# A change to a kernel

A Trainium2 kernel in raw Bass. Each change is traced through the code before it is run; then its result is given, and at the end why.

## The inputs

From the reference program:

~~~python
kernel_name = 'mk_flamingo_gated_d2_seqx_r8_1e4a97'
~~~

The reference program's inputs, by name, type and shape:

~~~text
x: float32 [16, 256, 128]
ctx_1024: float32 [16, 64, 128]
mask_BxS2_if1: int32 [16, 64]
mask_BxS2_ik0: int32 [16, 64]
g_xattn: float32 [2]
g_ffn: float32 [2]
L0_xattn_Wq: float32 [128, 128]
L0_xattn_Wk: float32 [128, 128]
L0_xattn_Wv: float32 [128, 128]
L0_xattn_Wo: float32 [128, 128]
L0_ffn_wqkv: float32 [2, 128, 1536]
L0_ffn_q_scale: float32 [2, 64]
L0_ffn_k_scale: float32 [2, 64]
L0_ffn_wo: float32 [2, 512, 128]
L0_ffn_ln_g: float32 [2, 128]
L0_ffn_ln_b: float32 [2, 128]
L0_ffn_w1: float32 [2, 128, 682]
L0_ffn_b1: float32 [2, 682]
L0_ffn_w2: float32 [2, 341, 128]
L0_ffn_b2: float32 [2, 128]
L1_xattn_Wq: float32 [128, 128]
L1_xattn_bq: float32 [128]
L1_xattn_Wk: float32 [128, 128]
L1_xattn_bk: float32 [128]
L1_xattn_Wv: float32 [128, 128]
L1_xattn_bv: float32 [128]
L1_xattn_Wfc: float32 [128, 128]
L1_xattn_bfc: float32 [128]
L1_ffn_router_w: float32 [8, 128]
L1_ffn_w1: float32 [128, 1536]
L1_ffn_w2: float32 [1536, 128]
~~~

## The kernel

This version passes the check below. Parts that the changes do not touch are left out, as marked.

~~~python
from contextlib import ExitStack
import numpy as np
import concourse.bass as bass
from concourse import mybir
F32 = mybir.dt.float32
F32R = mybir.dt.float32r
BF16 = mybir.dt.bfloat16
I32 = mybir.dt.int32
U32 = mybir.dt.uint32
ALU = mybir.AluOpType
ACT = mybir.ActivationFunctionType
AX_X = mybir.AxisListType.X
P = 128
D = 128
B, S, SC = 16, 256, 64
T = B * S // P
UPS = S // P
XH, XD = 16, 8
XP = XH // 2
HALF = D // 2
LH, LD, WIN = 8, 64, 64
LP = LH // 2
INNER = LH * LD
# ... lines 24 to 26 left out
EW = [128] * 4 + [256] * 4
E = len(EW)
CH = sum(EW) // P
UNROLL = 4
# ... lines 31 to 50 left out
def constants():
# ... lines 52 to 54 left out
    own = (p[:, None] % HALF // XD == np.arange(XH // 2)[None, :]).astype(f)
# ... lines 56 to 79 left out
def after(eng, sem, count):
    if count > 0:
        eng.wait_ge(sem, count)
def settle(eng, totals):
    for sem, count in totals:
        eng.wait_ge(sem, count)
class Shared:
    def __init__(self, nc, a, out, ctx):
        self.nc, self.a, self.out, self.ctx = nc, a, out, ctx
        def sb(name, cols, dt=F32, rows=P):
            return ctx.enter_context(nc.sbuf_tensor(name, [rows, cols], dt))
# ... lines 91 to 94 left out
        self.ident = c32[:, 0:P]
        o, nt = P, UPS * 2 * LD
        self.own, self.own_pad = c32[:, o:o + XH // 2], c32[:, o + XH // 2:o + XH]
# ... lines 98 to 115 left out
        self.kT = [sb(f"kT{l}", 2 * B * SC, F32R) for l in range(2)]
        self.vall = [sb(f"vall{l}", B * D) for l in range(2)]
# ... lines 118 to 125 left out
        self.w1, self.w2, self.rw = sb("w1", CH * P), sb("w2", CH * D), sb("rw", E)
        self.s_aw, self.s_mw, self.s_ew = (ctx.enter_context(nc.semaphore(i)) for i in ("aw", "mw", "ew"))
        self.n_aw, self.n_mw = 16 * 8, 16 * 13
    def sem(self, name):
        return self.ctx.enter_context(self.nc.semaphore(name))
def tok(t, n):
    return t[:, D * n:D * n + D]
# ... lines 133 to 142 left out
class Phase:
# ... lines 144 to 146 left out
    def sb(self, label, cols, dt=F32, rows=P):
        return self.mem.enter_context(self.g.nc.sbuf_tensor(f"{self.name}_{label}", [rows, cols], dt))
    def many(self, label, n, cols, dt=F32):
        return [self.sb(f"{label}{i}", cols, dt) for i in range(n)]
    def bank(self, label, at, n=1):
        with ExitStack() as mem:
            if at:
                mem.enter_context(self.g.nc.psum_tensor(f"{self.name}_{label}_below", [P, 512 * at], F32))
            return mem.enter_context(self.g.nc.psum_tensor(f"{self.name}_{label}", [P, 512 * n], F32))
    def take(self, pe, l, label):
        for sem, count in self.taken[l][label]:
            pe.wait_ge(sem, count)
# ... lines 159 to 187 left out
class Norm:
    def __init__(self, g, name):
        self.g = g
        self.s_st, self.s_rs, self.s_nm = (g.sem(f"{name}_{i}") for i in ("stats", "rstd", "norm"))
    def stats(self, v, k, t, src):
        after(v, self.s_nm, k - 1)
        v.bn_stats(t[:, 0:6], src).then_inc(self.s_st, 1)
        v.wait_ge(self.s_st, 2 * k + 1)
        v.bn_aggr(t[:, 6:8], t[:, 0:6]).then_inc(self.s_st, 1)
    def rstd(self, g, k, t):
        g.wait_ge(self.s_st, 2 * k + 2)
        after(g, self.s_nm, k - 1)
        g.tensor_scalar(t[:, 8:9], t[:, 7:8], 1e-5, None, ALU.add).then_inc(self.s_rs, 1)
        g.wait_ge(self.s_rs, 2 * k + 1)
        g.tensor_tensor(t[:, 9:10], t[:, 8:9], self.g.neg_half, ALU.pow).then_inc(self.s_rs, 1)
    def norm(self, v, k, t, dst, src):
        v.wait_ge(self.s_rs, 2 * k + 2)
        v.tensor_scalar(dst, src, t[:, 6:7], t[:, 9:10], ALU.subtract, ALU.mult).then_inc(self.s_nm, 1)
class Setup(Phase):
# ... lines 207 to 234 left out
    def sync(self, sp, l, s):
        g, a = self.g, self.g.a
        if s == -3:
# ... lines 238 to 245 left out
            for i in range(2):
                sp.dma_start(self.maskci[SC * i:SC * i + SC, :], a["mask0T"]).then_inc(self.s_mc, 16)
# ... lines 248 to 263 left out
    def product_k(self, pe, l, i):
        for j in range(2):
            at = slice(512 * j, 512 * j + 512)
# ... lines 267 to 309 left out
    def scalar(self, act, l, s):
# ... lines 311 to 314 left out
        if s in (3, 4):
            for q in (2 * s - 6, 2 * s - 5):
                act.wait_ge(self.s_vq, q + 1)
                act.activation(g.vall[1][:, 512 * q:512 * q + 512], self.ps_v1[q], ACT.Copy).then_inc(self.s_v1, 1)
# ... lines 319 to 325 left out
    def small_parts(self, v, l, i):
# ... lines 327 to 331 left out
        else:
            v.tensor_tensor(low, src, low, ALU.subtract).then_inc(self.s_kl, 1)
    def masked_v(self, v, q):
        g = self.g
        v.wait_ge(self.s_vp, q + 1)
        v.tensor_tensor(g.vall[0][:, 512 * q:512 * q + 512].rearrange("p (b d) -> p b d", d=D),
                        self.ps_v0[q].rearrange("p (b d) -> p b d", d=D),
                        self.maskw[:, 4 * q:4 * q + 4].unsqueeze(2).broadcast_to([P, 4, D]), ALU.mult).then_inc(self.s_ve, 1)
    def vector(self, v, l, s):
        g = self.g
        if s == -3:
# ... lines 343 to 346 left out
            for rows, to, at in ((slice(SC, P), slice(0, B), slice(0, B)), (slice(0, SC), slice(1, B), slice(0, B - 1)),
                                 (slice(0, SC), slice(0, 1), slice(B - 1, B))):
                v.tensor_scalar(self.maskw[rows, to], self.maskci[rows, at], 0.0, None, ALU.not_equal).then_inc(self.s_md, 1)
# ... lines 350 to 364 left out
    def pad_row(self, v, l):
        row = slice(HALF, HALF + 1)
        for i in range(2):
            v.tensor_scalar(self.g.kTm[row, B * SC * i:B * SC * i + B * SC], self.g.mask1[row, :] if l else self.maski[0][row, :], 0.0,
                            -1e10 * XD ** 0.5 if l else PADDED, ALU.is_equal, ALU.mult).then_inc(self.s_mk, 1)
    def gpsimd(self, p, l, s):
# ... lines 371 to 375 left out
        c, wait = divmod(s - 2 * T - 8, 3)
        if 0 <= c < 8 and not wait:
            at, keys = slice(512 * (c % 4), 512 * (c % 4) + 512), slice(512 * (c % 2), 512 * (c % 2) + 512)
# ... lines 379 to 382 left out
            if c < 4:
                k = g.kT[1][:, at]
                p.tensor_tensor(k, k, g.mask1[:, keys], ALU.mult).then_inc(self.s_km, 1)
            else:
                p.tensor_copy(g.kTm[0:HALF, at], g.kT[1][0:HALF, at]).then_inc(self.s_km, 1)
        if s == 4:
            p.wait_ge(self.s_rest, 32)
            p.tensor_copy(g.c16[:, :], self.c16f[:, :]).then_inc(self.s_c16, 1)
LAG = 8
class Cross(Phase):
    def __init__(self, g):
# ... lines 394 to 402 stand in the diff
        self.vpair = self.many("vpair", 2, XP * 32)
        self.e, self.eT = self.many("e", 2, XH * SC), self.many("eT", 2, XH * SC)
        self.od = self.many("od", 2, 2 * P)
        self.on, self.onT = self.many("on", 2, D), self.many("onT", 2, D)
        self.st, self.stat = self.many("st", 4, 32), self.many("stat", 2, 2 * XH)
        self.banks = []
        for l, (s, t, x, q, o, w) in enumerate(((0, 2, 4, 5, 6, 7), (4, 2, 6, 7, 0, 1))):
            self.banks.append([self.bank(f"ps_s{l}", s, 2), self.bank(f"ps_t{l}", t, 2), self.bank(f"ps_x{l}", x),
                               self.bank(f"ps_q{l}", q), self.bank(f"ps_o{l}", o), self.bank(f"ps_w{l}", w)])
# ... lines 412 to 417 left out
            load_mlp_weights(sp, self.g, 0)
    def tensor(self, pe, l, s):
        g = self.g
        ps_s, ps_t, ps_x, ps_q, ps_o, ps_w = self.banks[l]
        n = s - 3
        if 0 <= n < T:
            k, b = T * l + n, n // 2
            pe.wait_ge(self.s_qc, k + 1)
# ... lines 426 to 437 stand in the diff
        n = s - 2
        if 0 <= n < T:
            k = T * l + n
            pe.wait_ge(self.s_hc, k + 1)
            after(pe, self.s_qc, k)
            after(pe, self.s_qr, k)
            if n == 0:
                self.take(pe, l, "q")
                pe.wait_ge(self.setup.s_wq[l], 32)
            for i in range(2):
                m = pe.matmul(ps_q[:, P * i:P * i + P], g.wq[l][:, P * i:P * i + P], self.hT[n % 2][:, :], start=True, stop=True)
            m.then_inc(self.s_q, 1)
        n = s - 6
        if 0 <= n < T:
            k = T * l + n
            pe.wait_ge(self.s_on, 2 * k + 2)
            after(pe, self.s_up, k)
            if n == 0:
                self.take(pe, l, "w")
            pe.transpose(ps_w[:, P:2 * P], self.on[n % 2][:, :], g.ident).then_inc(self.s_nt, 1)
        n = s - 5
        if 0 <= n < T:
# ... lines 460 to 463 left out
            if n == 0:
                self.take(pe, l, "o")
            for pair in range(XP):
                r, j = divmod(pair, 4)
# ... lines 468 to 471 left out
        if 0 <= n < T:
# ... lines 473 to 475 left out
            if n == 0:
                self.take(pe, l, "t")
            for i in range(XP):
                m = pe.transpose(ps_t[:, P * i:P * i + P], self.e[n % 2][:, P * i:P * i + P], g.ident)
            m.then_inc(self.s_t, 1)
# ... lines 481 to 488 left out
        if 0 <= n < T:
            k = T * l + n
            pe.wait_ge(self.s_nc, k + 1)
# ... lines 492 to 495 left out
        if 0 <= n < T:
            k = T * l + n
            pe.wait_ge(self.s_hn, k + 1)
# ... lines 499 to 502 left out
            pe.transpose(ps_x[:, 0:P], self.h[n % 2][:, :], g.ident).then_inc(self.s_h, 1)
    def scalar(self, act, l, s):
        g = self.g
        _, ps_t, ps_x, ps_q, ps_o, ps_w = self.banks[l]
        if s == -3:
            act.wait_ge(self.setup.s_tri, 16)
            for t in self.qlm:
                act.activation(t[HALF:P, :].rearrange("p (i t) -> p i t", i=2),
                               g.tri[HALF:P, :].unsqueeze(1).broadcast_to([HALF, 2, P]), ACT.Copy).then_inc(self.s_cr, 1)
            for t in self.khm:
                act.activation(t[HALF:P, :].rearrange("p (h k) -> p h k", k=SC),
                               g.causal[HALF:P, :].unsqueeze(1).broadcast_to([HALF, XH, SC]), ACT.Copy).then_inc(self.s_cr, 1)
        n = s - 1
        if 0 <= n < T:
            k, t = T * l + n, self.st[n % 4]
            act.wait_ge(self.s_rs, self.rooted(l, n))
            after(act, self.s_h, k - 1)
            act.activation(self.h[n % 2][:, :], tok(g.x, n), ACT.Identity, bias=t[:, 20:21], scale=t[:, 18:19]).then_inc(self.s_hn, 1)
        m = n - LAG
        if not l and 0 <= m < T:
            t = self.st[n % 4]
            act.wait_ge(self.s_rs, self.rooted(0, n))
            act.activation(tok(g.y, m), tok(g.x, m), ACT.Identity, bias=t[:, 21:22], scale=t[:, 19:20]).then_inc(self.s_yn, 1)
        n = s - 5
        if 0 <= n < T:
            k = T * l + n
            act.wait_ge(self.s_t, k + 1)
            after(act, self.s_o, k - 1)
            act.activation(self.eT[n % 2][:, :], ps_t[:, :], ACT.Copy).then_inc(self.s_tc, 1)
        n = s - 2
        if 0 <= n < T:
            k = T * l + n
            act.wait_ge(self.s_h, k + 1)
            after(act, self.s_q, k - 1)
            act.activation(self.hT[n % 2][:, :], ps_x[:, 0:P], ACT.Copy).then_inc(self.s_hc, 1)
        n = s - 4
        if 0 <= n < T:
            act.wait_ge(self.s_sm, 2 * (T * l + n) + 2)
            act.activation(self.e[n % 2][:, :], self.e[n % 2][:, :], ACT.Exp, scale=XD ** -0.5).then_inc(self.s_e, 1)
        n = s - 2
        if 0 <= n < T:
# ... lines 544 to 548 left out
            for i in range(2 if l else 1):
                at = slice(P * i, P * i + P) if l else slice(0, 2 * P)
                q = act.activation(self.qhh[n % 2][:, at], ps_q[:, at], ACT.Identity, bias=g.bq[:, i:i + 1] if l else 0.0)
            q.then_inc(self.s_qc, 1)
        n = s - 6
        if 0 <= n < T:
            k = T * l + n
            act.wait_ge(self.s_nt, k + 1)
            after(act, self.s_w, k - 1)
            act.activation(self.onT[n % 2][:, :], ps_w[:, P:2 * P], ACT.Identity, bias=g.bvc if l else 0.0).then_inc(self.s_nc, 1)
        n = s - 5
        if 0 <= n < T:
# ... lines 561 to 563 left out
            act.activation(self.od[n % 2][:, :], ps_o[:, 0:2 * P], ACT.Copy).then_inc(self.s_oc, 1)
    def vector(self, v, l, s):
        g = self.g
        ps_s, _, _, ps_q, ps_o, ps_w = self.banks[l]
        if s == -3 and l:
            v.wait_ge(self.s_kb, T)
            self.setup.pad_row(v, 1)
        n = s - 4
        if 0 <= n < T:
# ... lines 573 to 580 stand in the diff
        if 0 <= n < T:
            k = T * l + n
            v.wait_ge(self.s_ot, k + 1)
            v.reciprocal(inv, o4[:, :, 16:18]).then_inc(self.s_on, 1)
        if 0 <= s - 7 < T:
            m = s - 7
            v.wait_ge(self.s_w, T * l + m + 1)
            if m == 0:
                v.wait_ge(self.setup.s_tanh, 1)
            if l:
                v.wait_ge(self.s_xb, m + 2)
            v.scalar_tensor_tensor(out=tok(g.x, m), in0=ps_w[:, 0:D], scalar=g.tg[:, l:l + 1], in1=tok(g.x, m),
                                   op0=ALU.mult, op1=ALU.add).then_inc(self.s_up, 1)
        if 0 <= n < T:
            k = T * l + n
            after(v, self.s_nt, k - 1)
            v.wait_ge(self.s_on, 2 * k + 1)
            v.tensor_tensor(self.on[n % 2][:, :].rearrange("p (r e d) -> p r e d", e=2, d=XD),
                            o4[:, :, 0:16].rearrange("p r (e d) -> p r e d", e=2),
                            inv.unsqueeze(3).broadcast_to([P, XP, 2, XD]), ALU.mult).then_inc(self.s_on, 1)
        n = s
        if 0 <= n < T:
            k, t = T * l + n, self.st[n % 4]
            if l:
                v.wait_ge(self.mlp.s_up, n + 1)
            elif n in self.setup.x_parts:
                v.wait_ge(self.setup.s_x[self.setup.x_parts.index(n)], 16)
            after(v, self.s_hn, k - 3)
            v.bn_stats(t[:, 0:6], tok(g.x, n)).then_inc(self.s_ln, 1)
            v.wait_ge(self.s_ln, 2 * k + 1)
            v.bn_aggr(t[:, 12:14], t[:, 0:6]).then_inc(self.s_ln, 1)
        n = s - 7
        if not l and 0 <= n < T:
            t = self.st[(n + LAG) % 4]
            v.wait_ge(self.s_up, n + 1)
            after(v, self.s_yn, n - 3)
            v.bn_stats(t[:, 6:12], tok(g.x, n)).then_inc(self.s_ly, 1)
            v.wait_ge(self.s_ly, 2 * n + 1)
            v.bn_aggr(t[:, 14:16], t[:, 6:12]).then_inc(self.s_ly, 1)
        n = s - 3
        if 0 <= n < T:
            k = T * l + n
            v.wait_ge(self.s_s, k + 1)
            v.tensor_reduce(self.stat[n % 2][:, 0:XH], ps_s[:, :].rearrange("p (h k) -> p h k", k=SC), AX_X, ALU.max, negate=True)\
                .then_inc(self.s_sm, 1)
        n = s - 2
        if 0 <= n < T:
# ... lines 628 to 630 left out
            up = slice(0, HALF)
            if l:
                for i in range(2):
                    at = slice(P * i, P * i + P)
# ... lines 635 to 639 left out
    def roots(self, p, l, n):
        t, lo, hi = self.st[n % 4], 0 if n < T else 1, 2 if not l and n >= LAG else 1
        k = self.rooted(l, n) - 3
        both = t[:, 12:16].rearrange("p (a b) -> p a b", b=2)
        if n < T:
            p.wait_ge(self.s_ln, 2 * (T * l + n) + 2)
            after(p, self.s_hn, T * l + n - 3)
        if hi == 2:
            p.wait_ge(self.s_ly, 2 * (n - LAG) + 2)
            after(p, self.s_yn, n - LAG - 3)
        p.tensor_scalar(t[:, 16 + lo:16 + hi], both[:, lo:hi, 1], 1e-5, None, ALU.add).then_inc(self.s_rs, 1)
        p.wait_ge(self.s_rs, k + 1)
        p.tensor_tensor(t[:, 18 + lo:18 + hi], t[:, 16 + lo:16 + hi], self.g.neg_half.broadcast_to([P, hi - lo]), ALU.pow)\
            .then_inc(self.s_rs, 1)
        p.wait_ge(self.s_rs, k + 2)
        for i in range(lo, hi):
            m = p.tensor_scalar(t[:, 20 + i:21 + i], t[:, 12 + 2 * i:13 + 2 * i], t[:, 18 + i:19 + i], -1.0, ALU.mult, ALU.mult)
        m.then_inc(self.s_rs, 1)
    def gpsimd(self, p, l, s):
        g = self.g
        if s == -3:
# ... lines 661 to 663 left out
            if l:
                for t in self.vpair:
                    p.tensor_copy(t[:, :].rearrange("p (r c) -> p r c", c=32)[:, :, 16:18],
                                  g.halves.unsqueeze(1).broadcast_to([P, XP, 2])).then_inc(self.s_z, 1)
# ... lines 668 to 671 left out
        if l and s == -3:
            p.wait_ge(self.setup.s_wo[1], 32)
            p.wait_ge(self.setup.s_tanh, 1)
            p.tensor_scalar(g.bfc[:, :], g.bfc[:, :], g.tg[:, 1:2], None, ALU.mult).then_inc(self.s_xb, 1)
        n = s - 4
        if l and 0 <= n < T:
            p.wait_ge(self.s_xb, n + 1)
            p.wait_ge(self.s_hn, T + n + 1)
            p.tensor_tensor(tok(g.x, n), tok(g.x, n), g.bfc[:, :], ALU.add).then_inc(self.s_xb, 1)
        n = s - 3
        if 0 <= n < T and n % 2 == 0:
# ... lines 683 to 695 left out
            if not l:
                p.tensor_tensor(self.vpair[b % 2][:, :].rearrange("p (r c) -> p r c", c=32)[:, :, 16:18],
                                g.halves.unsqueeze(1).broadcast_to([P, XP, 2]),
                                g.maskc[:, b:b + 1].unsqueeze(2).broadcast_to([P, XP, 2]), ALU.mult).then_inc(self.s_vb, 1)
        n = s - 1
        if 0 <= n < T:
            k, b = T * l + n, n // 2
            blk, keys, own, rows = ((self.khm, g.kTm, g.own_pad, HALF + 1), (self.khl, g.kT[l], g.own, P))[n % 2]
# ... lines 704 to 729 left out
class Local(Phase):
    def __init__(self, g):
        super().__init__(g, "a")
        self.mem = g.ctx
        self.s_tab, self.s_z, self.s_h, self.s_hc, self.s_vc, self.s_t, self.s_kc, self.s_s, self.s_en, self.s_et, self.s_o, \
            self.s_oc, self.s_y, self.s_yc, self.s_qk, self.s_v, self.s_sq, self.s_r, self.s_ss, self.s_n, self.s_hr, \
            self.s_wh, self.s_wr, self.s_nq, self.s_qc, self.s_mx, self.s_e, self.s_ec = (g.sem(f"a_{i}") for i in (
                "tab", "z", "h", "hc", "vc", "t", "kc", "s", "en", "et", "o", "oc", "y", "yc", "qk", "v", "sq", "r", "ss", "n",
                "hr", "wh", "wr", "nq", "qc", "mx", "e", "ec"))
        self.s_d, self.s_vx = [g.sem(f"a_d{i}") for i in range(UNROLL)], [g.sem(f"a_vx{i}") for i in range(2)]
        nt = UPS * 2 * LD
        self.rtab = self.sb("rtab", 2 * nt)
        self.h = self.many("h", UNROLL, D)
        self.hT, self.hTr = self.many("hT", UNROLL, D, F32R), self.many("hTr", UNROLL, D, F32R)
        self.wqh, self.wqr = self.sb("wqh", 3 * INNER, F32R), self.sb("wqr", 3 * INNER, F32R)
        self.sq = self.sb("sq", 2 * INNER)
        self.rot, self.rot2 = self.many("rot", 2, 2 * INNER), self.sb("rot2", 2 * INNER)
        self.stat = self.many("stat", UNROLL, 64)
# ... lines 748 to 781 left out
    def scores(self, pe, ps_s, pair, e, x, u, b):
        rows, at = slice(LD * e, LD * e + LD), P * (LP * e + pair)
        ky = self.kTr[b % 2][rows, S * pair:S * pair + S].rearrange("p (w k) -> p w k", k=WIN)
        own, other = local_keys(2 * u + x)
# ... lines 786 to 793 left out
    def tensor(self, pe, l, s):
        g = self.g
        ps_qk, ps_t, ps_a, ps_b, ps_s = self.banks[l]
# ... lines 797 to 871 left out
        if 0 <= n < T:
# ... lines 873 to 878 left out
            for pair in range(LP):
                for x in range(2):
                    vv = self.vx[b % 2] if 2 * u + x == 2 else self.vt[n % UNROLL]
                    for e in range(2):
                        at = P * (LP * e + pair) + WIN * x
# ... lines 884 to 902 left out
    def scalar(self, act, l, s):
        g = self.g
        ps_qk, ps_t, ps_a, ps_b, ps_s = self.banks[l]
# ... lines 906 to 938 left out
        if 0 <= n < T:
            k, stat = T * l + n, self.stat[n % UNROLL]
# ... lines 941 to 959 left out
    def rotate(self, v, ps_qk, n, k, i):
        nt, at, u = UPS * 2 * LD, slice(INNER * i, INNER * i + INNER), n % 2
# ... lines 962 to 969 left out
    def vector(self, v, l, s):
        g = self.g
        ps_qk, ps_t, ps_a, ps_b, ps_s = self.banks[l]
        nt = UPS * 2 * LD
# ... lines 974 to 987 left out
        if 0 <= n < T:
            k, stat = T * l + n, self.stat[n % UNROLL]
# ... lines 990 to 1003 left out
        if 0 <= n < T:
            k, stat = T * l + n, self.stat[n % UNROLL]
# ... lines 1006 to 1046 left out
        if 0 <= n < T:
            k, r = T * l + n, self.rot[n % 2][:, 0:INNER]
            v.wait_ge(self.s_r, 4 * k + 2)
            v.tensor_tensor(r, r, self.rot2[:, 0:INNER], ALU.add).then_inc(self.s_nq, 1)
# ... lines 1051 to 1054 left out
    def gpsimd(self, p, l, s):
# ... lines 1056 to 1068 left out
        if 0 <= n < T:
# ... lines 1070 to 1075 left out
            p.tensor_tensor(t[:, 48:64], t[:, 32:48], g.neg_half.broadcast_to([P, 16]), ALU.pow).then_inc(self.s_n, 1)
            p.wait_ge(self.s_r, 4 * k + 4)
            p.tensor_tensor(r, r, self.rot2[:, INNER:], ALU.add).then_inc(self.s_n, 1)
        n = s - 2
        if 0 <= n < T:
# ... lines 1081 to 1083 left out
            p.tensor_tensor(r, r, t[:, 56:64].unsqueeze(2).broadcast_to([P, LH, LD]), ALU.mult).then_inc(self.s_n, 1)
class Mlp(Phase):
    def __init__(self, g):
        super().__init__(g, "f")
        self.mem = g.ctx
        self.s_z, self.s_t, self.s_hc, self.s_g, self.s_a, self.s_y, self.s_yc, self.s_gl, self.s_ac, self.s_up = (
            g.sem(f"f_{i}") for i in ("z", "t", "hc", "g", "a", "y", "yc", "gl", "ac", "up"))
        self.s_d = [g.sem(f"f_d{i}") for i in range(UNROLL)]
        self.ln = Norm(g, "f_ln")
        self.h, self.hn, self.hT = self.many("h", UNROLL, D), self.many("hn", 2, D), self.many("hT", 2, D)
        self.st = self.many("st", 2, 16)
# ... lines 1095 to 1108 left out
    def tensor(self, pe, l, s):
        g = self.g
        ps_x, ps_g, ps_a, ps_y = self.banks[l]
# ... lines 1112 to 1114 left out
        if 0 <= n < T:
            k, u = T * l + n, n % 2
            pe.wait_ge(self.ln.s_nm, k + 1)
# ... lines 1118 to 1120 left out
            pe.transpose(ps_x[u][:, 0:P], self.hn[u][:, :], g.ident).then_inc(self.s_t, 1)
        n = s - 7
        if 0 <= n < T:
# ... lines 1124 to 1132 left out
            m.then_inc(self.s_y, 1)
        n = s - 5
        if 0 <= n < T:
            k, u = T * l + n, n % 2
            pe.wait_ge(self.s_hc, k + 1)
# ... lines 1138 to 1151 left out
    def scalar(self, act, l, s):
        g = self.g
        ps_x, ps_g, ps_a, ps_y = self.banks[l]
        if s == 0:
            act.wait_ge(g.s_mw, g.n_mw * (l + 1))
        if s == 14 and not l:
            act.wait_ge(self.local.s_y, T)
# ... lines 1159 to 1163 left out
        if 0 <= n < T:
            k, u = T * l + n, n % 2
            act.wait_ge(self.s_t, k + 1)
            after(act, self.s_g, k - 1)
            after(act, self.s_a, k - 1)
            act.activation(self.hT[u][:, :], ps_x[u][:, 0:P], ACT.Identity, bias=g.vec[:, 1:2], scale=g.vec[:, 0:1])\
                .then_inc(self.s_hc, 1)
# ... lines 1171 to 1178 left out
    def vector(self, v, l, s):
        g = self.g
        ps_x, ps_g, ps_a, ps_y = self.banks[l]
# ... lines 1182 to 1185 left out
        if 0 <= n < T:
# ... lines 1187 to 1189 left out
            after(v, self.s_y, k - 1)
            for c, w in enumerate(HCH):
                at = slice(P * c, P * c + P)
                v.scalar_tensor_tensor(out=self.act[u][0:w, at], in0=ps_a[u][0:w, at], scalar=g.vec[0:w, 2 + c:3 + c],
                                       in1=self.gl[u][0:w, at], op0=ALU.add, op1=ALU.mult).then_inc(self.s_ac, 1)
        n = s - 3
        if 0 <= n < T:
            after(v, self.s_t, T * l + n - 1)
            self.ln.norm(v, T * l + n, self.st[n % 2], self.hn[n % 2][:, :], self.h[n % UNROLL][:, :])
        n = s - 9
        if l and 0 <= n < T:
            v.wait_ge(self.s_yc, T + n + 1)
            v.scalar_tensor_tensor(out=tok(g.x, n), in0=self.yo[n % 2][:, :], scalar=g.tg[:, 2:3], in1=tok(g.x, n),
                                   op0=ALU.mult, op1=ALU.add).then_inc(self.s_up, 1)
        n = s - 8
        if 0 <= n < T:
            v.wait_ge(self.s_y, T * l + n + 1)
            if l:
                after(v, self.s_up, n - 1)
            dst = self.yo[n % 2][:, :] if l else tok(g.y, n)
            v.tensor_tensor(dst, ps_y[n % 2][:, 0:D], tok(g.y, n), ALU.add).then_inc(self.s_yc, 1)
        n = s - 2
        if 0 <= n < T:
            k = T * l + n
            v.wait_ge(self.s_d[n % UNROLL], landed(k))
            self.ln.stats(v, k, self.st[n % 2], self.h[n % UNROLL][:, :])
    def clear(self, p):
        for t in self.h[::UPS]:
            p.memset(t[0:1, 64:D], 0.0).then_inc(self.s_z, 1)
        p.wait_ge(self.s_z, 2)
        for t in self.act:
            p.memset(t[64:P, 2 * P:3 * P], 1.0).then_inc(self.s_z, 1)
        p.wait_ge(self.s_z, 4)
    def gpsimd(self, p, l, s):
        n = s - 2
        if 0 <= n < T:
            self.ln.rstd(p, T * l + n, self.st[n % 2])
# ... lines 1227 to 1244 stand in the diff
        if n == T - 1:
# ... lines 1246 to 1341 stand in the diff
        if later:
            v.wait_ge(self.s_yw, 2 * n + 2)
            v.scalar_tensor_tensor(out=tok(g.x, n), in0=self.ys[n % 2][:, :], scalar=g.tg[:, 3:4], in1=tok(g.x, n),
                                   op0=ALU.mult, op1=ALU.add).then_inc(self.s_up, 1)
        if top:
            v.wait_ge(self.s_top, 6 * i + 4)
# ... lines 1348 to 1360 stand in the diff
            p.tensor_scalar(t[:, 24:32], g.iota, t[:, 16:17], t[:, 20:21], ALU.is_equal, ALU.mult).then_inc(self.s_comb, 1)
            p.wait_ge(self.s_comb, 4 * n + 2)
            p.tensor_scalar(t[:, 32:40], g.iota, t[:, 17:18], t[:, 21:22], ALU.is_equal, ALU.mult).then_inc(self.s_comb, 1)
            p.wait_ge(self.s_comb, 4 * n + 3)
            p.tensor_tensor(t[:, 40:48], t[:, 24:32], t[:, 32:40], ALU.add).then_inc(self.s_comb, 1)
def build(nc, a, out):
    with ExitStack() as ctx:
        g = Shared(nc, a, out, ctx)
        setup = Setup(g)
        setup.close()
        experts = Experts(g)
        experts.close()
# ... lines 1373 to 1375 left out
        cross = Cross(g)
        cross.close()
        cross.setup = local.setup = setup
        cross.mlp, local.cross, local.mlp, mlp.local, experts.cross = mlp, cross, mlp, local, cross
        cross.taken[0] = {"x": [], "q": [], "s": [(setup.s_ve, 4)], "t": [(setup.s_v1, 2)],
                          "o": [(setup.s_v1, 3)], "w": [(setup.s_v1, 4)]}
        local.taken[0] = {"a": [(cross.s_hc, T)], "qk": [(cross.s_sm, 2 * T)], "t": [(cross.s_tc, T)],
                          "b": [(cross.s_qc, T), (cross.s_qr, T)],
                          "s": [(cross.s_oc, T), (cross.s_on, 2 * T), (cross.s_nc, T), (cross.s_up, T)]}
        for l in range(2):
            k = T * (l + 1)
            mlp.taken[l] = {"x": [(local.s_sq, 2 * k), (local.s_r, 4 * k)], "g": [(local.s_e, 8 * k)],
                            "a": [(local.s_ec, k), (local.s_qc, k), (local.s_kc, k)],
                            "y": [(local.s_yc, k), (local.s_oc, k), (local.s_vc, k)] + [(s, k // 2) for s in local.s_vx]}
        local.taken[1] = {"qk": [(mlp.s_gl, 3 * T)], "a": [(mlp.s_hc, T)], "b": [(mlp.s_hc, T)], "t": [(mlp.s_ac, 3 * T)],
                          "s": [(mlp.s_yc, T)]}
        cross.taken[1] = {"x": [(mlp.s_hc, 2 * T)], "q": [(mlp.s_hc, 2 * T)], "s": [(mlp.s_gl, 6 * T)], "t": [(mlp.s_ac, 6 * T)],
                          "o": [(mlp.s_yc, 2 * T)], "w": [(mlp.s_yc, 2 * T)]}
        experts.taken[0] = {"x": [(cross.s_hc, 2 * T)], "r": [(cross.s_qc, 2 * T), (cross.s_qr, 2 * T)],
# ... lines 1395 to 1430 stand in the diff
          "L1_xattn_bk", "L1_xattn_bv", "L1_xattn_bfc", "L1_ffn_w1", "L1_ffn_w2"]
_TRANSPOSED = {"L0_xattn_WqT": "L0_xattn_Wq", "L0_xattn_WkT": "L0_xattn_Wk", "L0_xattn_WvT": "L0_xattn_Wv",
               "L0_xattn_WoT": "L0_xattn_Wo", "L1_xattn_WqT": "L1_xattn_Wq", "L1_xattn_WkT": "L1_xattn_Wk",
               "L1_xattn_WvT": "L1_xattn_Wv", "L1_xattn_WfcT": "L1_xattn_Wfc", "router_wT": "L1_ffn_router_w"}
def kernel(**inputs):
    import concourse.bacc as _bacc
    from concourse.bass_utils import run_bass_kernel_spmd as _run
    nc = _bacc.Bacc("TRN2", target_bir_lowering=False, num_devices=1)
    arrays = {n: np.ascontiguousarray(inputs[n]) for n in _AS_IS}
    arrays.update({n: np.ascontiguousarray(np.asarray(inputs[m]).T) for n, m in _TRANSPOSED.items()})
    arrays["ctxT"] = np.ascontiguousarray(np.asarray(inputs["ctx_1024"]).reshape(B * SC, D).T)
# ... lines 1442 to 1452 left out
~~~

## The check

Each version is built for the chip and then run in the instruction-level simulator with its race detector on. The run must end, and the outputs must be finite and agree with the reference within bounds. A version can fail by a data race, a semaphore race, a deadlock, NaN or inf, wrong values, a read of memory that it has not written, or a refusal by the build. The simulator fills memory that was never written with NaN and refuses most reads of bytes that still belong to an earlier tile.

## Change 1, to the kernel above

~~~diff
--- before.py
+++ after.py
@@ -394,9 +394,9 @@
         super().__init__(g, "x")
         self.s_z, self.s_h, self.s_hc, self.s_q, self.s_qc, self.s_kb, self.s_cr, self.s_qr, self.s_vb, self.s_s, \
             self.s_e, self.s_t, self.s_tc, self.s_o, self.s_oc, self.s_w, self.s_up, self.s_sm, self.s_ot, self.s_on, \
-            self.s_nt, self.s_nc, self.s_ln, self.s_ly, self.s_rs, self.s_hn, self.s_yn, self.s_xb = (g.sem(f"x_{i}") for i in (
+            self.s_nt, self.s_nc, self.s_ln, self.s_ly, self.s_rs, self.s_hn, self.s_yn, self.s_xb, self.s_sh = (g.sem(f"x_{i}") for i in (
                 "z", "h", "hc", "q", "qc", "kb", "cr", "qr", "vb", "s", "e", "t", "tc", "o", "oc", "w", "up", "sm",
-                "ot", "on", "nt", "nc", "ln", "ly", "rs", "hn", "yn", "xb"))
+                "ot", "on", "nt", "nc", "ln", "ly", "rs", "hn", "yn", "xb", "sh"))
         self.khl, self.khm = self.many("khl", 2, XH * SC, F32R), self.many("khm", 2, XH * SC, F32R)
         self.qhh, self.qlm = self.many("qhh", 2, 2 * P, F32R), self.many("qlm", 2, 2 * P, F32R)
         self.h, self.hT = self.many("h", 2, D), self.many("hT", 2, D)
@@ -426,12 +426,17 @@
             pe.wait_ge(self.s_qr, k + 1)
             pe.wait_ge(self.s_kb, k + 2 - k % 2)
             pe.wait_ge(self.s_cr, 4 * (l + 1))
-            after(pe, self.s_sm, 2 * k)
+            if l:
+                after(pe, self.s_sh, n)
+            else:
+                after(pe, self.s_sm, 2 * k)
             if n == 0:
                 self.take(pe, l, "s")
             rows = HALF + 1 if l or n % 2 else P
             for i in range(2):
                 dst, at, half = ps_s[:, 512 * i:512 * i + 512], slice(512 * i, 512 * i + 512), slice(P * i, P * i + P)
+                if l and i:
+                    after(pe, self.s_sm, 2 * k)
                 pe.matmul(dst, self.qhh[n % 2][:, half], self.khl[b % 2][:, at], start=True, stop=False)
                 m = pe.matmul(dst, self.qlm[n % 2][0:rows, half], self.khm[b % 2][0:rows, at], start=False, stop=True)
             m.then_inc(self.s_s, 1)
@@ -573,8 +578,12 @@
             k = T * l + n
             v.wait_ge(self.s_sm, 2 * k + 1)
             after(v, self.s_t, k - 1)
-            v.tensor_tensor(self.e[n % 2][:, :].rearrange("p (h k) -> p h k", k=SC), ps_s[:, :].rearrange("p (h k) -> p h k", k=SC),
-                            self.stat[n % 2][:, 0:XH].unsqueeze(2).broadcast_to([P, XH, SC]), ALU.add).then_inc(self.s_sm, 1)
+            parts = 2 if l else 1
+            for i in range(parts):
+                at, heads = slice(512 * i, 512 * i + 1024 // parts), slice(XH // 2 * i, XH // 2 * i + XH // parts)
+                v.tensor_tensor(self.e[n % 2][:, at].rearrange("p (h k) -> p h k", k=SC), ps_s[:, at].rearrange("p (h k) -> p h k", k=SC),
+                                self.stat[n % 2][:, heads].unsqueeze(2).broadcast_to([P, XH // parts, SC]), ALU.add)\
+                    .then_inc(self.s_sm if i == parts - 1 else self.s_sh, 1)
         n = s - 6
         o4 = ps_o[:, 256:512].rearrange("p (r c) -> p r c", c=32)
         inv = self.stat[n % 2][:, XH:2 * XH].rearrange("p (r e) -> p r e", e=2)
@@ -1227,18 +1236,27 @@
 class Experts(Phase):
     def __init__(self, g):
         super().__init__(g, "m")
-        self.s_t, self.s_hc, self.s_r, self.s_p, self.s_y, self.s_up, self.s_h, self.s_re, self.s_sq, self.s_top, self.s_comb, \
-            self.s_yw, self.s_out = (g.sem(f"m_{i}") for i in (
-                "t", "hc", "r", "p", "y", "up", "h", "re", "sq", "top", "comb", "yw", "out"))
+        self.s_wh, self.s_wl, self.s_t, self.s_hc, self.s_hf, self.s_hl, self.s_r, self.s_p, self.s_y, self.s_up, self.s_h, \
+            self.s_re, self.s_sq, self.s_top, self.s_comb, self.s_yw, self.s_out = (g.sem(f"m_{i}") for i in (
+                "wh", "wl", "t", "hc", "hf", "hl", "r", "p", "y", "up", "h", "re", "sq", "top", "comb", "yw", "out"))
         self.ln = Norm(g, "m_ln")
-        self.h, self.hT, self.st = self.many("h", 2, D), self.many("hT", 2, D), self.many("st", 2, 16)
-        self.rt, self.ri = self.many("rt", 2, 64), self.many("ri", 2, E, U32)
-        self.up, self.yw, self.ys = self.many("up", 2, CH * P), self.many("yw", 2, E * D), self.many("ys", 2, D)
+        self.w1h, self.w1l = self.sb("w1h", CH * P, F32R), self.sb("w1l", CH * P, F32R)
+        self.h, self.st = self.many("h", 6, D), self.many("st", 2, 16)
+        keys = g.kT[0]
+        self.hTh, self.hTl = [keys[:, 0:512], keys[:, 512:1024]], [keys[:, 1024:1536], keys[:, 1536:2048]]
+        self.hT = self.sb("hT", 512)
+        self.probs, self.ri = self.sb("rt", 8 * 64), self.many("ri", 2, E, U32)
+        own = self.sb("up", CH * 512)
+        self.up = [[(g.y if c < 8 else g.vall[0])[:, 512 * (c % 8):512 * (c % 8) + 512] for c in range(CH)],
+                   [own[:, 512 * c:512 * c + 512] for c in range(CH)]]
+        self.yw, self.ys = self.sb("yw", E * D), self.many("ys", 2, D)
         self.ps_h = [self.bank(f"ps_h{i}", at) for i, at in enumerate((4, 5, 0))]
         self.ps_y, self.ps_x, self.ps_r = self.bank("ps_y", 2, 2), self.bank("ps_x", 6), self.bank("ps_r", 7)
+    def rt(self, n):
+        return self.probs[:, 64 * (n % 8):64 * (n % 8) + 64]
     def sync(self, sp, l, s):
         g = self.g
-        n = s - 5
+        n = s - 8
         if 0 <= n < T:
             sp.wait_ge(self.s_up, n + 1)
             sp.dma_start(g.out.rearrange("b s d -> (b s) d")[P * n:P * n + P, :], tok(g.x, n)).then_inc(self.s_out, 16)
@@ -1246,96 +1264,119 @@
             sp.wait_ge(self.s_out, 16 * T)
     def tensor(self, pe, l, s):
         g = self.g
-        if s == 0:
-            pe.wait_ge(g.s_ew, 48)
-        n = s - 2
-        if 0 <= n < T:
-            pe.wait_ge(self.ln.s_nm, n + 1)
-            after(pe, self.s_hc, n)
-            if n == 0:
+        b, r = divmod(s - 2, 4)
+        if 0 <= b < T // 4 and r == 0:
+            after(pe, self.s_hc, b)
+            after(pe, self.s_hf, b)
+            after(pe, self.s_hl, b)
+            if b == 0:
                 self.take(pe, l, "x")
-            pe.transpose(self.ps_x[:, 0:P], self.h[n % 2][:, :], g.ident).then_inc(self.s_t, 1)
-        n = s - 3
-        if 0 <= n < T:
-            pe.wait_ge(self.s_hc, n + 1)
-            after(pe, self.s_p, n)
-            if n == 0:
-                self.take(pe, l, "r")
-                self.take(pe, l, "h")
-            pe.matmul(self.ps_r[:, 0:E], self.hT[n % 2][:, :], g.rw[:, :], start=True, stop=True).then_inc(self.s_r, 1)
-            for b in range(CH // 4):
-                after(pe, self.s_re, 3 * (n - 1) + b + 1)
-                for i in range(4):
-                    c = 4 * b + i
-                    m = pe.matmul(self.ps_h[b][:, P * i:P * i + P], g.w1[:, P * c:P * c + P], self.hT[n % 2][:, :],
-                                  start=True, stop=True)
-                m.then_inc(self.s_h, 1)
-        n = s - 4
-        if 0 <= n < T:
-            pe.wait_ge(self.s_sq, 3 * n + 3)
+            for u in range(4):
+                n = 4 * b + u
+                pe.wait_ge(self.ln.s_nm, n + 1)
+                pe.transpose(self.ps_x[:, P * u:P * u + P], self.h[n % 6][:, :], g.ident).then_inc(self.s_t, 1)
+        b, r = divmod(s - 3, 4)
+        if 0 <= b < T // 4:
+            if r == 0:
+                pe.wait_ge(self.s_hf, b + 1)
+                after(pe, self.s_p, b)
+                if b == 0:
+                    pe.wait_ge(g.s_ew, 48)
+                    self.take(pe, l, "r")
+                for u in range(4):
+                    m = pe.matmul(self.ps_r[:, E * u:E * u + E], self.hT[:, P * u:P * u + P], g.rw[:, :], start=True, stop=True)
+                m.then_inc(self.s_r, 1)
+                pe.wait_ge(self.s_hc, b + 1)
+                pe.wait_ge(self.s_hl, b + 1)
+                if b == 0:
+                    pe.wait_ge(self.s_wh, 1)
+                    pe.wait_ge(self.s_wl, 1)
+                    self.take(pe, l, "h")
+            for i in range(3):
+                c = 3 * r + i
+                at = slice(P * c, P * c + P)
+                after(pe, self.s_re, CH * b + c - 2)
+                pe.matmul(self.ps_h[i][:, :], self.w1h[:, at], self.hTh[b % 2], start=True, stop=False)
+                pe.matmul(self.ps_h[i][:, :], self.w1h[:, at], self.hTl[b % 2], start=False, stop=False)
+                pe.matmul(self.ps_h[i][:, :], self.w1l[:, at], self.hTh[b % 2], start=False, stop=True).then_inc(self.s_h, 1)
+        n = s - 7
+        if 0 <= n < T:
+            b, u = divmod(n, 4)
+            pe.wait_ge(self.s_sq, CH * b + CH)
             after(pe, self.s_yw, 2 * (n - 1) + 1)
             if n == 0:
                 self.take(pe, l, "y")
             c = 0
             for e, w in enumerate(EW):
                 for i in range(w // P):
-                    m = pe.matmul(self.ps_y[:, D * e:D * e + D], self.up[n % 2][:, P * c:P * c + P], g.w2[:, D * c:D * c + D],
+                    m = pe.matmul(self.ps_y[:, D * e:D * e + D], self.up[b % 2][c][:, P * u:P * u + P], g.w2[:, D * c:D * c + D],
                                   start=(i == 0), stop=(i == w // P - 1))
                     c += 1
             m.then_inc(self.s_y, 1)
     def scalar(self, act, l, s):
-        n = s - 2
-        if 0 <= n < T:
-            act.wait_ge(self.s_t, n + 1)
-            after(act, self.s_r, n - 1)
-            after(act, self.s_h, 3 * (n - 1))
-            act.activation(self.hT[n % 2][:, :], self.ps_x[:, 0:P], ACT.Copy).then_inc(self.s_hc, 1)
-        n = s - 3
-        if 0 <= n < T:
-            up = self.up[n % 2]
-            act.wait_ge(self.s_r, n + 1)
-            after(act, self.s_top, 6 * (n - 1))
-            act.activation(self.rt[n % 2][:, 0:E], self.ps_r[:, 0:E], ACT.Sigmoid).then_inc(self.s_p, 1)
-            after(act, self.s_y, n - 1)
-            for b in range(CH // 4):
-                act.wait_ge(self.s_h, 3 * n + b + 1)
-                act.activation(up[:, 512 * b:512 * b + 512], self.ps_h[b][:, :], ACT.Relu).then_inc(self.s_re, 1)
-            for b in range(CH // 4):
-                act.wait_ge(self.s_re, 3 * n + b + 1)
-                r = up[:, 512 * b:512 * b + 512]
-                act.activation(r, r, ACT.Square).then_inc(self.s_sq, 1)
+        g = self.g
+        if s == 0:
+            act.wait_ge(g.s_ew, 48)
+            act.wait_ge(self.ln.s_nm, 1)
+            act.activation(self.w1h[:, :], g.w1[:, :], ACT.Copy).then_inc(self.s_wh, 1)
+        b, r = divmod(s - 2, 4)
+        if 0 <= b < T // 4 and r == 0:
+            act.wait_ge(self.s_t, 4 * b + 4)
+            after(act, self.s_h, CH * (b - 1))
+            act.activation(self.hTh[b % 2], self.ps_x[:, :], ACT.Copy).then_inc(self.s_hc, 1)
+            after(act, self.s_r, b)
+            act.activation(self.hT[:, :], self.ps_x[:, :], ACT.Copy).then_inc(self.s_hf, 1)
+        b, r = divmod(s - 3, 4)
+        if 0 <= b < T // 4:
+            if r == 0:
+                act.wait_ge(self.s_r, b + 1)
+                after(act, self.s_top, 6 * (4 * b - 4))
+                act.activation(self.probs[:, 256 * (b % 2):256 * (b % 2) + 256].rearrange("p (t c) -> p t c", c=64)[:, :, 0:E],
+                               self.ps_r[:, 0:4 * E].rearrange("p (t e) -> p t e", e=E), ACT.Sigmoid).then_inc(self.s_p, 1)
+                after(act, self.s_y, 4 * (b - 1))
+            for i in range(3):
+                c = 3 * r + i
+                act.wait_ge(self.s_h, CH * b + c + 1)
+                act.activation(self.up[b % 2][c], self.ps_h[i][:, :], ACT.Relu).then_inc(self.s_re, 1)
+            for i in range(3):
+                c = 3 * r + i
+                act.wait_ge(self.s_re, CH * b + c + 1)
+                act.activation(self.up[b % 2][c], self.up[b % 2][c], ACT.Square).then_inc(self.s_sq, 1)
     def vector(self, v, l, s):
         g = self.g
-        n, i = s - 5, s - 3
-        rt, t, ti = self.rt[n % 2], self.rt[i % 2], self.ri[i % 2]
+        if s == 0:
+            v.wait_ge(self.s_wh, 1)
+            v.tensor_tensor(self.w1l[:, :], g.w1[:, :], self.w1h[:, :], ALU.subtract).then_inc(self.s_wl, 1)
+        n, i = s - 8, s - 4
+        rt, t, ti = self.rt(n), self.rt(i), self.ri[i % 2]
         later, top = 0 <= n < T, 0 <= i < T
         if later:
             v.wait_ge(self.s_comb, 4 * n + 4)
             v.wait_ge(self.s_y, n + 1)
-            v.tensor_tensor(self.yw[n % 2][:, :].rearrange("p (e d) -> p e d", d=D),
+            v.tensor_tensor(self.yw[:, :].rearrange("p (e d) -> p e d", d=D),
                             self.ps_y[:, :].rearrange("p (e d) -> p e d", d=D),
                             rt[:, 40:48].unsqueeze(2).broadcast_to([P, E, D]), ALU.mult).then_inc(self.s_yw, 1)
         if top:
-            v.wait_ge(self.s_p, i + 1)
-            after(v, self.s_yw, 2 * (i - 2) + 1)
+            v.wait_ge(self.s_p, i // 4 + 1)
+            after(v, self.s_yw, 2 * (i - 8) + 1)
             v.max(t[:, 8:16], t[:, 0:E]).then_inc(self.s_top, 1)
-        if 0 <= s < T:
-            v.wait_ge(self.cross.s_up, T + s + 1)
-            self.ln.stats(v, s, self.st[s % 2], tok(g.x, s))
+        m = s + 3
+        if 0 <= m < T:
+            v.wait_ge(self.cross.s_up, T + m + 1)
+            self.ln.stats(v, m, self.st[m % 2], tok(g.x, m))
         if top:
             v.wait_ge(self.s_top, 6 * i + 1)
             v.max_index(ti[:, :], t[:, 8:16], t[:, 0:E]).then_inc(self.s_top, 1)
         if later:
             v.wait_ge(self.s_yw, 2 * n + 1)
-            v.reduce_sum(self.ys[n % 2][:, :], self.yw[n % 2][:, :].rearrange("p (e d) -> p d e", d=D), axis=AX_X)\
-                .then_inc(self.s_yw, 1)
+            v.reduce_sum(self.ys[n % 2][:, :], self.yw[:, :].rearrange("p (e d) -> p d e", d=D), axis=AX_X).then_inc(self.s_yw, 1)
         if top:
             v.wait_ge(self.s_top, 6 * i + 2)
             v.tensor_copy(t[:, 16:18], ti[:, 0:2]).then_inc(self.s_top, 1)
-        if 0 <= s - 1 < T:
-            m = s - 1
-            after(v, self.s_t, m - 1)
-            self.ln.norm(v, m, self.st[m % 2], self.h[m % 2][:, :], tok(g.x, m))
+        m = s + 2
+        if 0 <= m < T:
+            after(v, self.s_t, m - 5)
+            self.ln.norm(v, m, self.st[m % 2], self.h[m % 6][:, :], tok(g.x, m))
         if top:
             v.wait_ge(self.s_top, 6 * i + 3)
             v.tensor_tensor(t[:, 18:19], t[:, 8:9], t[:, 9:10], ALU.add).then_inc(self.s_top, 1)
@@ -1348,13 +1389,19 @@
             v.tensor_scalar(t[:, 18:19], t[:, 18:19], 1e-20, None, ALU.add).then_inc(self.s_top, 1)
             v.wait_ge(self.s_top, 6 * i + 5)
             v.reciprocal(t[:, 19:20], t[:, 18:19]).then_inc(self.s_top, 1)
+        b, r = divmod(s - 2, 4)
+        if 0 <= b < T // 4 and r == 0:
+            v.wait_ge(self.s_hc, b + 1)
+            after(v, self.s_h, CH * (b - 1))
+            v.tensor_tensor(self.hTl[b % 2], self.ps_x[:, :], self.hTh[b % 2], ALU.subtract).then_inc(self.s_hl, 1)
     def gpsimd(self, p, l, s):
         g = self.g
-        if 0 <= s < T:
-            self.ln.rstd(p, s, self.st[s % 2])
-        n = s - 4
-        if 0 <= n < T:
-            t = self.rt[n % 2]
+        m = s + 3
+        if 0 <= m < T:
+            self.ln.rstd(p, m, self.st[m % 2])
+        n = s - 5
+        if 0 <= n < T:
+            t = self.rt(n)
             p.wait_ge(self.s_top, 6 * n + 6)
             p.tensor_scalar(t[:, 20:22], t[:, 8:10], t[:, 19:20], None, ALU.mult).then_inc(self.s_comb, 1)
             p.wait_ge(self.s_comb, 4 * n + 1)
@@ -1395,36 +1442,42 @@
                             "h": [(cross.s_sm, 4 * T), (cross.s_oc, 2 * T), (cross.s_on, 4 * T)], "y": [(cross.s_tc, 2 * T)]}
         stages, start = [], 0
         for stage, l, later in ((setup, 0, 0), (cross, 0, 0), (local, 0, T + 3), (mlp, 0, T), (local, 1, T + 4), (mlp, 1, T),
-                                (cross, 1, T + 3), (experts, 0, T + 3)):
+                                (cross, 1, T + 3), (experts, 0, T + 2)):
             start += later
             stages.append((stage, l, start))
-        steps = range(-3, start + T + 6)
+        steps = range(-3, start + T + 9)
+        def turn(step):
+            live = [x for x in stages if x[2] - 15 <= step]
+            for j in (0, 3):
+                if stages[j + 2][2] - 3 <= step < stages[j + 2][2] + 8:
+                    return live
+            return reversed(stages)
         block = ctx.enter_context(nc.Block())
         @block.sync
         def _(sp):
             for step in steps:
-                for stage, l, start in reversed(stages):
+                for stage, l, start in turn(step):
                     stage.sync(sp, l, step - start)
         @block.tensor
         def _(pe):
             for step in steps:
-                for stage, l, start in reversed(stages):
+                for stage, l, start in turn(step):
                     stage.tensor(pe, l, step - start)
         @block.scalar
         def _(act):
             setup.loads(act)
             for step in steps:
-                for stage, l, start in reversed(stages):
+                for stage, l, start in turn(step):
                     stage.scalar(act, l, step - start)
         @block.vector
         def _(v):
             for step in steps:
-                for stage, l, start in reversed(stages):
+                for stage, l, start in turn(step):
                     stage.vector(v, l, step - start)
         @block.gpsimd
         def _(p):
             for step in steps:
-                for stage, l, start in reversed(stages):
+                for stage, l, start in turn(step):
                     stage.gpsimd(p, l, step - start)
 _AS_IS = ["x", "mask_BxS2_if1", "mask_BxS2_ik0", "g_xattn", "g_ffn", "L0_ffn_wqkv", "L0_ffn_q_scale", "L0_ffn_k_scale",
           "L0_ffn_wo", "L0_ffn_ln_g", "L0_ffn_ln_b", "L0_ffn_w1", "L0_ffn_b1", "L0_ffn_w2", "L0_ffn_b2", "L1_xattn_bq",
~~~

### Trace

1. The hunks in order.
- Cross semaphores: adds `s_sh`.
- Cross `tensor`: for l=1 the first score bank waits on `s_sh`, the second on `s_sm`.
- Cross `vector`: for l=1 the add into `e` becomes two halves, incrementing `s_sh` then `s_sm`.
- Experts `__init__`: adds `w1h`/`w1l`, six `h`, `hTh`/`hTl` in `g.kT[0]`, a 512-column `hT`, `probs` of 8 slots, `up[0]` in `g.y` and `g.vall[0]`, one `yw`.
- Experts engine code: batches of 4 tiles, split F32R products, new offsets.
- `build`: experts offset T+2, steps to T+9, new `turn` order.

2. Cross scores. T = 16·256/128 = 32. In l=1, n=0 (k=32), `after(pe, self.s_sh, n)` waits for nothing and `take` guards the bank; at i=1, `after(pe, self.s_sm, 2 * k)` asks 64, the l=0 total. For n=1, bank 4 needs `s_sh`≥1 and bank 5 needs `s_sm`≥66. The reduce of tile 0 reads both banks, but the half-0 add waits `s_sm`≥65, so `s_sh`=1 comes after it. At n=31 the demands are 31 and 126. PE may write bank 4 while VectorE reads bank 5; different banks do not collide.

3. Does Exp see both halves? It waits for `s_sm`≥2k+2, set by the second add. The Trainium skill states that the VectorE queue is strict FIFO, and that the next op does not start until the pipe empties unless it is not held; its separate stale-read warning concerns a VectorE reader without a semaphore. Here the first half must finish no later than the second, which streams through the same pipe behind it. Slices are 0:512 with heads 0:8, and 512:1024 with heads 8:16. The count closes; the overlap of halves is on disjoint columns.

4. Memory of Experts. CH = (4·128+4·256)/128 = 12. New bytes per partition: w1h+w1l 12288, h 3072, st 128, hT 2048, probs 2048, ri 64, own 24576, yw 4096, ys 1024: 49344, about 25 KB more than before. `experts.close()` precedes other allocations, so later tensors may reuse the region. The printed part of Local alone holds 37888 bytes, and lines 748 to 781 hold more. Lines 1373 to 1375 and the total are left out, so no overlap with Cross can be shown.

5. Borrowed tensors. `g.kT[0]` has 2·16·64 = 2048 F32R columns, exactly four 512 pieces. `g.y` has 32·128 = 4096 columns for c<8; `vall[0]` has 2048 for c=8..11. The last printed reads of `g.y` are in MLP l=1, on VectorE at its step 39. Starts are cross 0, local 35, mlp 67, local 103, mlp 135, cross 170, experts 204, so that read is issued at step 174. The first Relu into `up[0]` is at 207 and depends through `s_h`, `s_hf`, `s_t` and `s_nm` on later VectorE instructions. Cross l=1 uses `kT[1]` and `kTm`. These reuses close.

6. Norm pipeline. `stats` uses m=s+3, `norm` m=s+2. At s=-3, stats(0); at s=-2, norm(0), whose `s_rs`≥2 comes from GpSimd at s=-3. stats(k) wants `s_nm`≥k-1, met the step before. The six `h` slots: norm m=10 at s=8 needs `s_t`≥5, and tile 4 is transposed at s=6. Tile 31 is normalised at s=29 and transposed at s=30 (b=7). The source x is awaited by `cross.s_up`≥T+m+1; cross finishes tile m 24 steps earlier. No cycle.

7. Batch b=0. PE at s=2 transposes four tiles, `s_t`=4. ScalarE copies to `hTh[0]` (`s_hc`=1), then to `hT` (`s_hf`=1). VectorE writes `hTl[0]` after `s_hc`. At s=3 PE runs the router, `s_r`=1, then chunks 0 to 2. For b=2, `hTh[0]` is overwritten after `s_h`≥12, the matmuls of b=0. For `hT`, `after(act, self.s_r, b)` covers its only reader. `hTl` carries the same 12(b-1) wait.

8. Hidden chunks. `after(pe, self.s_re, CH * b + c - 2)`: for b=1, c=0 this is 10, so chunk index 9, the previous user of `ps_h[0]`, is evacuated. Each chunk is start, middle, stop into one 512-column bank. Squares wait on their Relu. For b=2, `up[0]` is rewritten after `s_y`≥4, tiles 0 to 3; PE issues tile 3 at s=10 and ScalarE asks at s=11. Last batch b=7: squares end at s=34 with `s_sq`=96, and tile 28 asks 96 at s=35. Closed.

9. Routing slots. Sigmoid for b=2 overwrites slots 0 to 3 after `s_top`≥24, tiles 0 to 3. `v.max` of tile 8 waits `s_yw`≥1, the last use of slot 0. GpSimd takes n=s-5 after VectorE's i=s-4 one step earlier; the consumer n=s-8 asks `s_comb`≥4n+4. The single `yw` is safe: `wait_ge(self.s_yw, 2 * n + 2)` stands before the next multiply.

10. PE at step n+7 waits for `s_yw` of tile n-1, which VectorE issues first in that same step and which needs only `s_y`=n from the step before. `hTl` at the end of a VectorE step needs ScalarE's copy, which needs transposes placed first in that PE step. No cycle. Output tile 31 leaves at s=39, step 243; steps end at 244.

11. Split weights. ScalarE at s=0 waits `s_ew`≥48 and `s_nm`≥1, then writes `w1h`; VectorE writes `w1l` after `s_wh`; PE waits for both. Operands are F32R on both sides, written as F32R. hi·hi + hi·lo + lo·hi keeps near fp32 accuracy. PE reads `rw` and `w2` after its own `s_ew` wait.

12. Is `ps_x` shared by two readers? After `s_hc`, ScalarE still reads `ps_x` into `hT`, while VectorE reads `ps_x` into `hTl`; nothing orders these two reads. The Trainium skill says a ScalarE read with a VectorE read on one bank and quadrant raises a collision on silicon. There is no write here, so bytes are not in a memory race: the next write waits `s_hc`, `s_hf` and `s_hl`. Whether the check counts two reads as a bank conflict is not settled by the printed code. This stays open as the main risk.

13. `turn`. The windows are steps 32 to 42 and 132 to 142. There earlier stages come first; printed cross-stage waits run from later stages to earlier ones, so this order adds no printed cycle. Stages left out of `live` start more than 15 steps later; left-out lines may act earlier, but none is printed.

14. Weighing: values, counts, slots and progress close. The riskiest new access is the pair of reads of `ps_x`; later writes are closed by `after(pe, self.s_hf, b)` and `after(pe, self.s_hl, b)`, leaving only read against read. The forecast is a pass, with a bank conflict as the chief alternative.

Verdict before the run: it passes the check (chance of passing: 66 in 100).

### Result

The version failed with a data race.

~~~text
PsumBankConflict: PSUM bank conflict (core 0): DVE READ(m_ps_x) and the earlier Activation READ(m_ps_x) both use PSUM bank 6, partitions 0-31, and nothing orders them: the earlier instruction is Activation instruction #1761 and engine DVE is only synchronized with Activation instructions through #1760.
Prior Instruction I-15773 : ACT Activation out=[dt.float32@m_hT_set:[[512, 128], [1, 512]]] in=[dt.float32@m_ps_x_set:[[512, 128], [1, 512]], 0, 1, 0] func=ActivationFunctionType.Copy  update:S[m_hf]++1
Current Instruction I-21094 : DVE TensorTensor wait:S[m_hc]>=1 out=[dt.float32r@kT0_set+1024:[[2048, 128], [1, 512]]] in=[dt.float32@m_ps_x_set:[[512, 128], [1, 512]], dt.float32r@kT0_set:[[2048, 128], [1, 512]]] op=AluOpType.subtract  update:S[m_hl]++1
~~~

## Trying a fix

Step 12 found this fault: DVE READ(m_ps_x) waits only `m_hc` at 1, Activation #1760; Activation #1761, the `hT` copy raising `m_hf`, reads bank 6 too. Their order is missing. A wait for `s_hf` before the subtract supplies it and leaves both copies and the split intact.

~~~diff
--- before.py
+++ after.py
@@ -1393,4 +1393,5 @@
         if 0 <= b < T // 4 and r == 0:
             v.wait_ge(self.s_hc, b + 1)
+            v.wait_ge(self.s_hf, b + 1)
             after(v, self.s_h, CH * (b - 1))
             v.tensor_tensor(self.hTl[b % 2], self.ps_x[:, :], self.hTh[b % 2], ALU.subtract).then_inc(self.s_hl, 1)
~~~

The subtract now starts after both ScalarE reads of `ps_x`, and the next transposes still wait for all three readers. The new wait closes no cycle: the `hT` copy of batch b needs `s_r` at b, from a router product three steps earlier. No space changes. The remaining risk is a fault that the first one hid, such as the take of `h`, now one step earlier against left-out Cross lines, or a race in borrowed memory. Chance of passing: 82 in 100.

The patched version passed the check.

The run confirms that ordering the `hTl` subtraction after ScalarE's `hT` copy clears the check; it was not run on a chip. The patch cures the fault. It gives up the overlap of that copy with the subtraction. The previous router product adds no new wait from b=1 on: PE issues it before the transposes that both copies already wait for. The kept `s_hc` wait adds no order, since `s_hf` follows it in ScalarE's queue. The feared `h` take did not block the run.

## Why change 1 failed

The deciding rule is in the Trainium skill's PSUM page: two engines on one bank and quadrant at once collide, reads against reads included. Before the change ScalarE alone read `ps_x`, so the question did not arise.

On a chip the same pair can raise `PSUM_COLLISION` and return wrong data; overlap is likely at b=0, as `s_hc` releases the subtraction while ScalarE goes on to its second copy, but this was not run.

The trace in hindsight. Step 12 found the exact pair and then failed to close it: "Whether the check counts two reads as a bank conflict is not settled by the printed code." It had just stated a rule that needs no write, so the absence of a write was no defence. Step 14 then ranked an unordered, rule-breaking pair as an open risk and forecast a pass.

Step 3 itself names the exception of a next op that is not held, so an emptied pipe is not a general guarantee. Its conclusion that the second half's `s_sm` covers the first rests on in-order completion, inferred from strict FIFO. Those lines stand in the patched version; the pair drew no objection there, which settles nothing about the chip.

The counts of steps 4, 8 and 9 hold on recounting. Step 10 says that the multiply of tile n-1 "needs only `s_y`=n"; it also waits on `s_comb`, which GpSimd issues three steps earlier, so the conclusion of no cycle stands. Step 5 says that the reuses close, but no reader of `vall[0]` is printed, so for that tensor the passing run, not the trace, is the evidence.

To carry over. When a change adds a second engine reading a PSUM bank, order that read against every access of the other engine to the same bank and quadrant, reads included: a wait on the first of two copies leaves the second unordered.
